# A change to a kernel

A Trainium2 kernel in raw Bass. Each change is traced through the code before it is run; then its result is given, and at the end why.

## The inputs

From the reference program:

~~~python
kernel_name = 'mk_lm_tower_d4_tok_ids768_r4_a88902'
~~~

The reference program's inputs, by name, type and shape:

~~~text
x: int32 [16, 128]
L0_tok_token_emb_table: float32 [119547, 192]
L0_tok_token_type_emb_table: float32 [2, 192]
L0_tok_full_position_emb_table: float32 [128, 192]
L0_attn_Wq: float32 [192, 192]
L0_attn_bq: float32 [192]
L0_attn_Wk: float32 [192, 192]
L0_attn_bk: float32 [192]
L0_attn_Wv: float32 [192, 192]
L0_attn_bv: float32 [192]
L0_ffn_router_w: float32 [16, 192]
L0_ffn_w1: float32 [192, 3072]
L0_ffn_w2: float32 [3072, 192]
L1_attn_norm_w: float32 [192]
L1_attn_norm_b: float32 [192]
L1_attn_in_w: float32 [768, 192]
L1_attn_conv_w: float32 [384, 4]
L1_attn_conv_b: float32 [384]
L1_attn_xproj_w: float32 [44, 384]
L1_attn_dt_w: float32 [384, 12]
L1_attn_dt_b: float32 [384]
L1_attn_A_log: float32 [384, 16]
L1_attn_D: float32 [384]
L1_attn_out_w: float32 [192, 384]
L1_ffn_Wr: float32 [8, 192]
L1_ffn_W1: float32 [8, 768, 192]
L1_ffn_b1: float32 [8, 768]
L1_ffn_W2: float32 [8, 192, 768]
L1_ffn_b2: float32 [8, 192]
L1_ffn_sW1: float32 [768, 192]
L1_ffn_sb1: float32 [768]
L1_ffn_sW2: float32 [192, 768]
L1_ffn_sb2: float32 [192]
L2_attn_w_qkv: float32 [576, 192]
L2_attn_b_qkv: float32 [576]
L2_attn_w_proj: float32 [192, 192]
L2_attn_b_proj: float32 [192]
L2_ffn_P: float32 [8, 192, 16]
L2_ffn_C: float32 [8, 64, 16]
L2_ffn_W1: float32 [8, 64, 16, 32]
L2_ffn_b1: float32 [8, 64, 32]
L2_ffn_W2: float32 [8, 64, 32, 16]
L2_ffn_b2: float32 [8, 64, 16]
L2_ffn_G1: float32 [128, 64]
L2_ffn_g1b: float32 [64]
L2_ffn_G2: float32 [64, 192]
L2_ffn_g2b: float32 [192]
L3_attn_w_qkv: float32 [192, 2304]
L3_attn_scale: float32 [12]
L3_attn_w_out: float32 [768, 192]
L3_attn_b_out: float32 [192]
L3_ffn_switch_w: float32 [192, 8]
L3_ffn_switch_b: float32 [8]
L3_ffn_w1: float32 [8, 192, 768]
L3_ffn_b1: float32 [8, 768]
L3_ffn_w2: float32 [8, 768, 192]
L3_ffn_b2: float32 [8, 192]
~~~

## The kernel

This version passes the check below. Parts that the changes do not touch are left out, as marked.

~~~python
from contextlib import ExitStack
import concourse.bass as bass
from concourse import mybir
F32 = mybir.dt.float32
BF16 = mybir.dt.bfloat16
I32 = mybir.dt.int32
U32 = mybir.dt.uint32
U8 = mybir.dt.uint8
I16 = mybir.dt.int16
BF16_ONE = 0x3F80
ALU = mybir.AluOpType
ACT = mybir.ActivationFunctionType
AX = mybir.AxisListType
P = 128
NB = 16
D = 192
DC = 96
NG = 4
GS = NB // NG
GT = GS * P
# ... lines 21 to 25 left out
class Chain:
    def __init__(self, eng, sem):
        self.eng, self.sem, self.base, self.n = eng, sem, 0, 0
    def round(self, i, per_round, before=0):
        assert self.n == before
        self.base, self.n = before + i * per_round, 0
        self.per_round = per_round
    def end_round(self, before=0):
        assert self.n == self.per_round, self.n
        self.n = before
    def after(self, rounds):
        self.base, self.n = rounds * self.per_round, 0
    def step(self, ins):
        self.n += 1
        ins.then_inc(self.sem, 1)
        self.eng.wait_ge(self.sem, self.base + self.n)
# ... lines 42 to 52 left out
    def sb(self, name, shape, dt=F32):
        return self.ctx.enter_context(self.nc.sbuf_tensor(f"{self.name}_{name}", shape, dt))
# ... lines 55 to 63 left out
def embed_stage(nc, m, a):
    with Stage(nc, "emb") as s:
# ... lines 66 to 72 left out
        base, second = s.sb("base", [P, NB, D]), s.sb("second", [P, NB, D])
# ... lines 74 to 77 left out
        q_turned = s.sb("q_turned", [DC, 2, NW], BF16)
        q_row = s.sb("q_row", [P, NW])
# ... lines 80 to 90 left out
        def _(sp):
# ... lines 92 to 100 left out
            sp.dma_start(m.q_turned, q_turned[:]).then_inc(q_out, 16)
            sp.dma_start(m.q_row, q_row[:]).then_inc(q_out, 16)
# ... lines 103 to 127 left out
        def _(act):
# ... lines 129 to 134 left out
            for c in range(2):
                last = nc.scalar.activation(q_turned[:, c, :], q_ps[c][0:DC, :], ACT.Copy)
            last.then_inc(q_kept, 1)
            act.wait_ge(q_rows, 1)
            nc.scalar.activation(q_row[:].rearrange("p (n t) -> p n t", n=2), row_ps[:, :, 0:4 * DC], ACT.Copy)\
# ... lines 140 to 145 left out
        def _(v):
# ... lines 147 to 164 left out
            for b in range(NB):
                last = nc.vector.scalar_tensor_tensor(base[:, b, :], types[:, 0, :], seg_is[:, 0, b:b + 1], pos[:],
                                                      ALU.mult, ALU.add)
            c.step(last)
            v.wait_ge(second_ready, 1)
            c.step(nc.vector.tensor_tensor(base[:], base[:], second[:], ALU.add))
# ... lines 171 to 177 stand in the diff
    c.step(nc.vector.tensor_tensor(work, work, var, ALU.mult))
    c.step(nc.vector.tensor_scalar(work, work, -0.5, 0.5, ALU.mult, ALU.add))
    c.step(nc.vector.tensor_tensor(work, work, rstd, ALU.mult))
    c.step(nc.vector.tensor_tensor(rstd, rstd, work, ALU.add))
def exp_steps(nc, c, x, n, p, bits):
    c.step(nc.vector.tensor_scalar(x, x, -87.0, None, ALU.max))
    c.step(nc.vector.tensor_scalar(n, x, 1.44269504, RND, ALU.mult, ALU.add))
    c.step(nc.vector.tensor_scalar(n, n, -RND, None, ALU.add))
    c.step(nc.vector.scalar_tensor_tensor(x, n, -LN2_HI, x, ALU.mult, ALU.add))
    c.step(nc.vector.scalar_tensor_tensor(x, n, -LN2_LO, x, ALU.mult, ALU.add))
    c.step(nc.vector.tensor_scalar(p, x, 1.0 / 5040, None, ALU.mult))
    for inverse in (720, 120, 24, 6, 2, 1):
        c.step(nc.vector.scalar_tensor_tensor(p, p, 1.0 / inverse, x, ALU.add, ALU.mult))
# ... lines 191 to 201 stand in the diff
        rstd = s.sb("rstd", [P, NB])
        turned = [s.psum(f"turned{i}", [P, 2, 512]) for i in range(RING)]
        route_ps = [s.psum(f"route_ps{i}", [P, 512]) for i in range(2)]
        if router is not None:
            wr = s.sb("wr", [DC if wide is None else P, 2, n_routes])
# ... lines 207 to 213 left out
        if gate is not None:
            gate.tiles(s, HB)
        block = s.block()
        def half(k):
            return slice(k * HB, (k + 1) * HB)
        @block.sync
        def _(sp):
            if router is not None:
                sp.dma_start(wr[:], a[router]).then_inc(w_in, 16)
# ... lines 223 to 227 left out
            for dst, array, done in ahead:
                sp.dma_start(dst, a[array] if isinstance(array, str) else array).then_inc(done, 16)
        @block.vector
        def _(v):
            c = Chain(v, dve)
            def spread(k):
# ... lines 234 to 242 stand in the diff
                c.step(nc.vector.tensor_tensor(var[:, at], stats[:, at, 2], stats[:, at, 5], ALU.add))
                c.step(nc.vector.tensor_tensor(apart[:, at], apart[:, at], apart[:, at], ALU.mult))
                c.step(nc.vector.tensor_scalar(var[:, at], var[:, at], 1.0 / D, LN_EPS, ALU.mult, ALU.add))
                c.step(nc.vector.scalar_tensor_tensor(var[:, at], apart[:, at], 0.25, var[:, at], ALU.mult, ALU.add))
                v.sem_inc(var_ready, 1)
# ... lines 248 to 256 left out
            def rows(g):
                at = slice(g * GS, (g + 1) * GS)
                for t in range(g * GS, g * GS + GS // 2):
                    last = nc.vector.tensor_scalar(m.xn[:, t, :], src[:, t, :], rstd[:, t:t + 1], shifted[:, t:t + 1],
# ... lines 261 to 282 left out
            if tail is not None:
                tail(v)
        @block.tensor
        def _(pe):
            def turn(g):
# ... lines 288 to 291 left out
                for t in range(g * GS, (g + 1) * GS):
                    at, x = slice(t % GS * P, (t % GS + 1) * P), m.xn[:, t, :]
                    bank = turned[g % RING]
                    if wide is None:
# ... lines 296 to 301 left out
            def routes(g):
# ... lines 303 to 305 left out
                for t in range(g * GS, (g + 1) * GS):
                    for c in range(2):
                        at = (t % GS) * n_routes
                        rows_c = DC if wide is None else (P, D - P)[c]
                        last = nc.tensor.matmul(route_ps[g % 2][:, at:at + n_routes],
                                                (m.xt if wide is None else wide)[0:rows_c, c, t * P:(t + 1) * P],
                                                wr[0:rows_c, c, :], start=(c == 0), stop=(c == 1))
                last.then_inc(routed, 1)
            if router is not None:
                pe.wait_ge(w_in, 16)
            for g in range(NG):
                turn(g)
                if router is not None and g:
                    routes(g - 1)
            if router is not None:
                routes(NG - 1)
        @block.scalar
        def _(act):
            def keep_logits(g):
                act.wait_ge(routed, g + 1)
                nc.scalar.activation(m.logits[:, g * GS:(g + 1) * GS, 0:n_routes],
                                     route_ps[g % 2][:, 0:GS * n_routes].rearrange("p (t e) -> p t e", e=n_routes),
# ... lines 328 to 331 left out
            def keep_cols(g):
                act.wait_ge(turned_ready, g + 1)
                if wide is None:
                    nc.scalar.activation(m.xt[:, :, g * GT:(g + 1) * GT], turned[g % RING][0:DC], ACT.Copy)\
                        .then_inc(cols_ready, 1)
                else:
                    cols = slice(g * GT, (g + 1) * GT)
                    nc.scalar.activation(wide[:, 0, cols], turned[g % RING][:, 0], ACT.Copy)
                    for row in (0, D - P):
                        last = nc.scalar.activation(wide[row:row + D - P, 1, cols], turned[g % RING][0:D - P, 1],
                                                    ACT.Copy)
                    last.then_inc(cols_ready, 1)
            def rows(g):
                act.wait_ge(scaled, g * GS // HB + 1)
                for t in range(g * GS + GS // 2, (g + 1) * GS):
                    last = nc.scalar.activation(m.xn[:, t, :], src[:, t, :], ACT.Identity, bias=shifted[:, t:t + 1],
# ... lines 348 to 352 left out
            for g in range(NG):
# ... lines 354 to 357 left out
                    for j in range(NG // 2, NG):
                        rows(j)
                if router is not None and g:
                    keep_logits(g - 1)
            if router is not None:
                keep_logits(NG - 1)
# ... lines 364 to 370 stand in the diff
        gain = s.sb("gain", [P, D])
        shift = s.sb("shift", [P, D])
        turned = [s.psum(f"turned{i}", [P, 2, 512]) for i in range(RING)]
        names = "w_in dve var_ready std_ready scaled second_ready std2_ready y_rows act_rows rows_ready turned_ready cols_ready"
        (w_in, dve, var_ready, std_ready, scaled, second_ready, std2_ready, y_rows, act_rows, rows_ready, turned_ready,
         cols_ready) = (s.sem(n) for n in names.split())
        block = s.block()
        def half(k):
            return slice(k * HB, (k + 1) * HB)
# ... lines 380 to 382 left out
        def _(sp):
            sp.dma_start(gain[:], a[affine[0]]).then_inc(w_in, 16)
            sp.dma_start(shift[:], a[affine[1]]).then_inc(w_in, 16)
            for dst, array, done in ahead:
# ... lines 387 to 389 left out
            for g in range(NG):
                pool.wait_ge(y_rows, g + 1)
                pool.wait_ge(act_rows, g + 1)
                nc.gpsimd.tensor_tensor(m.h[:, group(g)], m.h[:, group(g)], y[:, group(g)], ALU.add)
        @block.vector
        def _(v):
# ... lines 396 to 404 stand in the diff
                c.step(nc.vector.tensor_tensor(plain[:, at], stats[:, at, 2], stats[:, at, 5], ALU.add))
                c.step(nc.vector.tensor_tensor(apart[:, at], apart[:, at], apart[:, at], ALU.mult))
                c.step(nc.vector.tensor_scalar(plain[:, at], plain[:, at], 1.0 / D, None, ALU.mult))
                c.step(nc.vector.scalar_tensor_tensor(plain[:, at], apart[:, at], 0.25, plain[:, at], ALU.mult, ALU.add))
                c.step(nc.vector.tensor_scalar(var[:, at], plain[:, at], LN_EPS, None, ALU.add))
                v.sem_inc(var_ready, 1)
# ... lines 411 to 462 left out
        def _(act):
            def rows(g):
                act.wait_ge(scaled, g * GS // HB + 1)
# ... lines 466 to 482 left out
class Gate:
    def __init__(self, E, top, soft_first, bias=None, keep_probs=False, keep_rank=False):
        self.E, self.top, self.soft_first, self.bias = E, top, soft_first, bias
        self.keep_probs, self.keep_rank = keep_probs, keep_rank
    def tiles(self, s, n):
        E = self.E
        self.n = n
        self.top_v = s.sb("top_v", [P, n])
        self.e, self.rank, self.whole, self.part = (s.sb(x, [P, n, E]) for x in ("e", "rank", "whole", "part"))
        self.bits = s.sb("bits", [P, n, E], I32)
        self.work = s.sb("work", [P, n, E, E])
        self.bias_sb = s.sb("bias", [P, E])
    def rank_steps(self, nc, c, vals):
        E = self.E
        for e in range(E):
# ... lines 498 to 500 left out
            if e + 1 < E:
                last = nc.vector.tensor_tensor(self.work[:, :, e, e + 1:E], vals[:, :, e + 1:E],
                                               vals[:, :, e:e + 1].to_broadcast([P, self.n, E - 1 - e]), ALU.is_gt)
        c.step(last)
        c.step(nc.vector.tensor_reduce(self.rank[:], self.work[:], AX.X, ALU.add))
    def steps(self, nc, c, m, at):
        E, full = self.E, [P, self.n, self.E]
        lg, share, top_v, e, rank = m.logits[:, at, 0:E], m.gate[:, at, 0:E], self.top_v, self.e, self.rank
# ... lines 509 to 524 left out
        if self.keep_probs:
            c.step(nc.vector.tensor_reduce(m.prob_max[:, at], e[:], AX.X, ALU.max))
            c.step(nc.vector.tensor_copy(m.chosen[:, at], rank[:]))
        else:
            c.step(nc.vector.tensor_reduce(top_v[:], share, AX.X, ALU.add))
            c.step(nc.vector.reciprocal(top_v[:], top_v[:]))
# ... lines 531 to 536 stand in the diff
    first = [sum(tiles[:e]) for e in range(E)]
    owner = [e for e in range(E) for _ in range(tiles[e])]
    REST = D - P
    with Stage(nc, name) as s:
        ht = [s.sb(f"ht{i}", [P, GT]) for i in range(NHT)]
        up = [s.psum(f"up{i}", [P, 512]) for i in range(NUP)]
# ... lines 543 to 545 left out
        dn_ready, dn_added = s.sem("dn_ready"), s.sem("dn_added")
        dve = s.sem("dve")
        gate.tiles(s, HB)
# ... lines 549 to 555 left out
        def _(pe):
            def up_products(g, p):
                cols = slice(g * GT, (g + 1) * GT)
                for f in (2 * p, 2 * p + 1):
# ... lines 560 to 562 left out
                    nc.tensor.matmul(up[k % NUP][:], w1_sb[:, 0, f, :], wide[:, 0, cols], start=True, stop=False)
                for f in (2 * p, 2 * p + 1):
                    rows = slice(REST * (f % 2), REST * (f % 2 + 1))
                    nc.tensor.matmul(up[(g * NT + f) % NUP][:], w1_sb[rows, 1, f, :], wide[rows, 1, cols],
                                     start=False, stop=True).then_inc(up_ready, 1)
            def down_products(g, e):
                x = g * E + e
                pe.wait_ge(h_ready, g * NT + first[e] + tiles[e])
                if x >= 2:
                    pe.wait_ge(dn_added, x - 1)
# ... lines 573 to 588 left out
        def _(act):
            for g in range(NG):
                for f in range(NT):
                    k = g * NT + f
                    act.wait_ge(up_ready, k + 1)
                    if k >= NHT:
                        old = k - NHT
                        act.wait_ge(dn_ready, old // NT * E + owner[old % NT] + 1)
                    nc.scalar.activation(ht[k % NHT][:], up[k % NUP][:], func).then_inc(h_ready, 1)
        @block.vector
        def _(v):
            c = Chain(v, dve)
            c.step(nc.vector.memset(gate.work[:], 0.0))
            for k in range(2):
                gate.steps(nc, c, m, slice(k * HB, (k + 1) * HB))
            for g in range(NG):
                for e in range(E):
                    x = g * E + e
                    v.wait_ge(dn_ready, x + 1)
                    v.wait_ge(dn_added, x)
                    for t in range(g * GS, (g + 1) * GS):
# ... lines 610 to 615 stand in the diff
W1_COLS, W2_COLS = 2 * F3 * P, (F3 + 1) * D
XRING, ORING = 6, 4
EARLY = 2
XW = D + 1
def grouped_stage(nc, m, a, w):
    with Stage(nc, "gr") as s:
# ... lines 622 to 631 left out
        ahead = s.sb("ahead", [P, E3, NB], BF16)
        total = s.sb("total", [P, E3], BF16)
        n_tiles, ends, starts = (s.sb(n, [P, E3]) for n in ("n_tiles", "ends", "starts"))
# ... lines 635 to 653 left out
        (placed, tiles_known, counted, split, cleared, scattered, turned, kept_x,
         homed, w1_ready, w2_ready, up_ready, h_ready, dn_ready, o_ready, s_up, s_h, s_dn, s_added, dve) = (s.sem(n) for n in (
             "placed tiles_known counted split cleared scattered turned kept_x "
             "homed w1_ready w2_ready up_ready h_ready dn_ready o_ready s_up s_h s_dn s_added dve").split())
        rows_in = [s.sem(f"rows_in{i}") for i in range(XRING)]
        stored = [s.sem(f"stored{i}") for i in range(ORING)]
        back = [s.sem(f"back{b}") for b in range(NB)]
# ... lines 661 to 664 left out
        def _(sp):
# ... lines 666 to 674 left out
            for b in range(NB):
                sp.dma_start(brought[:, b], o_rows[b]).then_inc(back[b], 16)
# ... lines 677 to 716 left out
        def _(pe):
# ... lines 718 to 726 left out
            def shared_down(g):
                pe.wait_ge(s_h, F3 * (g + 1))
                for t in range(GS):
                    j = g * GS + t
                    if j >= 2:
                        pe.wait_ge(s_added, j - 1)
# ... lines 733 to 766 left out
            flat = [x[:].rearrange("p e t -> p (e t)") for x in (picked_bf, ahead)]
# ... lines 768 to 771 left out
            for g in range(EARLY):
# ... lines 773 to 775 left out
            shared_down(EARLY - 1)
            pe.wait_ge(s_added, GS * EARLY)
# ... lines 778 to 787 left out
            for g in range(EARLY, NG):
                shared_up(g)
                if g > EARLY:
# ... lines 791 to 793 left out
        def _(act):
# ... lines 795 to 803 left out
            for g in range(EARLY):
# ... lines 805 to 812 left out
            for g in range(EARLY, NG):
                keep_shared(g)
        @block.vector
        def _(v):
# ... lines 817 to 828 left out
            c.step(nc.vector.tensor_tensor(ahead[:], upto[:], picked[:], ALU.subtract))
# ... lines 830 to 835 left out
            c.step(nc.vector.tensor_tensor_scan(ends[:], m.ones[:, 0:E3], n_tiles[:], 0.0, ALU.mult, ALU.add))
            c.step(nc.vector.tensor_tensor(starts[:], ends[:], n_tiles[:], ALU.subtract))
# ... lines 838 to 847 left out
            c.step(nc.vector.tensor_tensor(past[:], along(tiles[:], 2, ids), along(ends[0:1, :], 1, ids), ALU.is_ge))
# ... lines 849 to 856 left out
            def add_shared(g):
                for t in range(GS):
                    j = g * GS + t
                    v.wait_ge(s_dn, j + 1)
                    nc.vector.scalar_tensor_tensor(m.h[:, j, :], dn[j % 2][:, 0:D], 0.2, m.h[:, j, :],
                                                   ALU.mult, ALU.add).then_inc(s_added, 1)
# ... lines 863 to 875 left out
            for g in range(EARLY):
# ... lines 877 to 880 left out
                    keep_x(i + 1)
                if i:
                    keep_o(i - 1)
            keep_o(NT3 - 1)
            for b in range(NB):
                v.wait_ge(back[b], 16)
# ... lines 887 to 894 stand in the diff
KEY_OF = (0, 0, 1)
RET_GROUPS = (4, 4, 4, 2, 2)
def retention_stage(nc, m, w, scratch):
    ends = [sum(RET_GROUPS[:i + 1]) - 1 for i in range(len(RET_GROUPS))]
    with Stage(nc, "ret") as s:
        wq, wk, wkv, bq, bk, bkv, decay, mean_w, w_in = (w.wq, w.wk, w.wkv, w.bq, w.bk, w.bkv, w.decay, w.mean_w,
# ... lines 901 to 909 left out
        back = s.sb("back", [P, NB, D])
# ... lines 911 to 920 left out
        def batches(i):
            return slice(ends[i] + 1 - RET_GROUPS[i], ends[i] + 1)
        @block.sync
        def _(sp):
            for i in range(len(ends)):
                sp.wait_ge(normed, i + 1)
                for b in range(NB)[batches(i)]:
                    sp.dma_start(scratch[b:b + 1].rearrange("b h s d -> s (b h) d"), o[:, b]).then_inc(stored, 16)
                sp.wait_ge(stored, 16 * (ends[i] + 1))
                sp.dma_start(back[:, batches(i), :], scratch[batches(i)].rearrange("b h s d -> b (h s d)")
                             .rearrange("b (s e) -> s b e", e=D)).then_inc(back_in, 16)
        @block.tensor
        def _(pe):
# ... lines 934 to 970 left out
            def turn(b):
                pe.wait_ge(ot_kept, b + 1)
                pe.wait_ge(o_added, b)
                pe.wait_ge(mean_kept, sum(e <= b - 1 for e in ends))
                pe.wait_ge(eps_added, sum(e <= b - 2 for e in ends))
# ... lines 976 to 983 left out
            def variances(i):
                n = RET_GROUPS[i] * H0
                pe.wait_ge(rsq_ready, i + 1)
                pe.wait_ge(o_added, min(ends[i] + 2, NB))
# ... lines 988 to 992 left out
            for b in range(NB):
                scores(b)
                if b - 1 in ends:
                    means(ends.index(b - 1))
                if b - 2 in ends:
                    variances(ends.index(b - 2))
# ... lines 999 to 1004 left out
            means(len(ends) - 1)
            variances(len(ends) - 1)
        @block.scalar
        def _(act):
# ... lines 1009 to 1027 left out
            for b in range(NB):
                if b - 2 in ends:
                    roots(ends.index(b - 2))
# ... lines 1031 to 1033 left out
            roots(len(ends) - 1)
        @block.vector
        def _(v):
# ... lines 1037 to 1056 left out
            def sums(i):
                n = RET_GROUPS[i]
                v.wait_ge(o_added, ends[i] + 1)
                nc.vector.tensor_reduce(rs[:, 0:n], o[:, batches(i)], AX.X, ALU.add).then_inc(rs_ready, 1)
            def centre(i):
                n = RET_GROUPS[i]
                heads = [P, n, H0, HD0]
                x, part = o[:, batches(i)], sq[:, 0:n]
# ... lines 1065 to 1071 left out
            def scaled(i):
                n = RET_GROUPS[i]
                heads = [P, n, H0, HD0]
                x = o[:, batches(i)]
                spread = o_ps[:, 432:432 + n * H0].rearrange("p (b h) -> p b h", h=H0)
                v.wait_ge(var_ready, i + 1)
                nc.vector.tensor_scalar(var[:, 0:n], spread, LN_EPS, None, ALU.add).then_inc(eps_added, 1)
                v.wait_ge(std_ready, i + 1)
                c.step(nc.vector.reciprocal(inv[:, 0:n], std[:, 0:n]))
                newton_steps(nc, c, inv[:, 0:n], var[:, 0:n], std[:, 0:n])
# ... lines 1082 to 1088 stand in the diff
            v.wait_ge(w_in, 128)
            biased(0)
            for b in range(NB):
                decayed(b)
                if b - 1 in ends:
                    centre(ends.index(b - 1))
                if b - 2 in ends:
                    scaled(ends.index(b - 2))
                if b - 4 in ends:
                    add_back(ends.index(b - 4))
                if b + 1 < NB:
                    biased(b + 1)
                gather(b)
                if b in ends:
                    sums(ends.index(b))
# ... lines 1104 to 1112 stand in the diff
E7, F7 = 8, 6
N_ABOVE = 3
def switch_stage(nc, m, a):
    with Stage(nc, "sw") as s:
        w1 = s.sb("w1", [P, 2, E7 * F7, P])
        w2 = s.sb("w2", [P, E7 * F7, D])
        b1 = s.sb("b1", [P, E7 * F7])
        b2 = s.sb("b2", [P, E7, D])
        base = s.sb("base", [P, E7])
# ... lines 1122 to 1126 left out
        wide = s.sb("wide", [P, NB * D])
        above = [wide[:].bitcast(BF16)[:, i * T:(i + 1) * T] for i in range(N_ABOVE)]
# ... lines 1129 to 1140 left out
        y = wide[:].rearrange("p (t d) -> p t d", d=D)
# ... lines 1142 to 1145 left out
        HB = NB // 2
# ... lines 1147 to 1159 left out
        def _(sp):
# ... lines 1161 to 1163 left out
            sp.dma_start(base[:], a["slot_base"]).then_inc(consts_in, 16)
# ... lines 1165 to 1186 left out
        def _(pool):
            nc.gpsimd.memset(zero[:], 0.0).then_inc(zeroed, 1)
            for b in range(NB):
                pool.wait_ge(placed, b // HB + 1)
# ... lines 1191 to 1200 left out
        def _(pe):
            nc.tensor.transpose(col_ps[0:NB, 0:P], m.prob_max[:], m.ident[:]).then_inc(turned, 1)
            pe.wait_ge(zeroed, 1)
            for k in range(2):
                nc.tensor.matmul(cnt_ps[k][:, 0:HB * E7], m.ones[0:SLOT_P, :], zero[:, 0:HB * E7], start=True,
                                 stop=False)
            for i in range(2 * NB):
                k, j = divmod(i, NB)
                pe.wait_ge(compared, i + 1)
                for t in range(HB):
                    at = (k * HB + t) * P
                    last = nc.tensor.matmul(cnt_ps[k][:, t * E7:(t + 1) * E7], above[i % N_ABOVE][:, at:at + P],
                                            route[:, j, :], start=False,
                                            stop=(j == NB - 1 and t == HB - 1))
# ... lines 1215 to 1269 left out
        def _(v):
# ... lines 1271 to 1275 left out
            c.step(nc.vector.tensor_tensor(count[:], m.chosen[:], along(base[:], 1, full), ALU.mult))
            c.step(nc.vector.tensor_reduce(start[:], count[:], AX.X, ALU.add))
            v.wait_ge(key_in, 16)
            def compare(i):
# ... lines 1280 to 1283 left out
                lo, hi, at = k * HB * P, (k + 1) * HB * P, j * P
# ... lines 1285 to 1294 left out
            def place(k):
                at = slice(k * HB, (k + 1) * HB)
                chosen = m.chosen[:, at, :]
                v.wait_ge(counted, (k + 1) * NB)
                c.step(nc.vector.tensor_tensor(count[:, at].rearrange("p t e -> p (t e)"), cnt_ps[k][:, 0:HB * E7],
# ... lines 1300 to 1359 left out
NSP = 2 * QP
# ... lines 1361 to 1371 left out
    def step(self, ins):
        self.need(self.mark(ins))
# ... lines 1374 to 1390 left out
def split_w1(nc, v, w, h):
    x, part = w.w1[:, h], [p[:, h] for p in w.w1_part]
    base = 3 * h
    v.wait_ge(w.w1_in[h], 16)
    nc.vector.tensor_copy(part[0], x).then_inc(w.split_own, 1)
    v.wait_ge(w.split_own, base + 1)
    nc.vector.tensor_tensor(x, x, part[0], ALU.subtract).then_inc(w.split_own, 1)
    v.wait_ge(w.split_own, base + 2)
    nc.vector.tensor_copy(part[1], x).then_inc(w.split_own, 1)
    v.wait_ge(w.split_own, base + 3)
    nc.vector.tensor_tensor(part[2], x, part[1], ALU.subtract).then_inc(w.w1_split, 1)
def codes_stage(nc, m, a, w):
    with Stage(nc, "cod") as s:
# ... lines 1404 to 1416 left out
        wt = [s.sb(f"wt{i}", [P, 2 * NSP, GT], BF16) for i in range(2)]
# ... lines 1418 to 1454 left out
        def _(sp):
            for dst, src in ((sel_z[:].bitcast(I16), "sel_z"),
                             (sel_g[:].bitcast(I16), "sel_g"), (b2, "S_b2"), (b2d[:], "S_b2d"), (b1[:], "S_b1"), (w2[:], "S_w2"),
                             (g1[:], "S_g1"), (g1b[:], "S_g1b"), (g2[:], "S_g2")):
                sp.dma_start(dst, a[src]).then_inc(w_in, 16)
# ... lines 1460 to 1489 left out
        def _(pe):
# ... lines 1491 to 1549 left out
            def unit(g, k, j):
# ... lines 1551 to 1561 left out
                nc.tensor.matmul(gate[j][:], sel_g[:, code, :], wt[g % 2][:, 2 * (QP * (k // HT) + j) + half, :],
                                 start=True, stop=True).then_inc(gate_ready, 1)
            def down(step):
                g, k = step // STEPS, step % STEPS
                half = k // HT
                if k % HT == 0:
                    pe.wait_ge(comb_kept, step // HT)
                    for q in range(2 * NPART):
                        for j in range(QP):
                            n = 2 * (QP * half + j) + q % 2
                            nc.tensor.matmul(comb[32 * j:32 * j + 32, :], b2_part[q // 2][:, n, :],
                                             wt[g % 2][:, n, :], start=(q == 0), stop=False)
# ... lines 1574 to 1639 left out
        def _(act):
            def keep(n, dst, src, func=ACT.Copy, bias=0.0):
                act.wait_ge(misc_ready, n + 1)
                nc.scalar.activation(dst, src, func, bias=bias).then_inc(misc_kept, 1)
            def keep_first(n, dst, src):
                act.wait_ge(first_ready, n + 1)
                nc.scalar.activation(dst, src(first_bank[n % len(first_bank)]), ACT.Copy).then_inc(first_kept, 1)
# ... lines 1647 to 1650 left out
            def turned_to(g, t):
                return wt[g % 2][:, :, t * P:(t + 1) * P]
# ... lines 1653 to 1875 left out
def s_l2ffn(nc, m, a):
    with Stage(nc, "codw") as s:
# ... lines 1878 to 1886 left out
        norm_stage(nc, m, a, "n5", ahead=[
            (w.w1[:, 0], a["S_w1"][:, 0], w.w1_in[0]), (w.proj[:], "S_proj", w.p_in), (w.codes[:], "S_codes", w.p_in),
            (w.sel_w[:].bitcast(I16), "sel_w", w.p_in), (w.w1[:, 1], a["S_w1"][:, 1], w.w1_in[1])],
            tail=lambda v: split_w1(nc, v, w, 0))
# ... lines 1891 to 1915 left out
def mamba_stage(nc, m, w):
    NIT = ROUNDS_M * DS
    with Stage(nc, "mam") as s:
        in_w, conv_w, conv_b, xproj, dt_w, dt_b = w.in_w, w.conv_w, w.conv_b, w.xproj, w.dt_w, w.dt_b
        decay, skip, out_w, pick, w_in = w.decay, w.skip, w.out_w, w.pick, w.w_in
# ... lines 1921 to 1990 left out
        def _(pool):
# ... lines 1992 to 2011 left out
            for r in range(ROUNDS_M):
                for n in range(DS):
# ... lines 2014 to 2024 left out
                    if r + 1 < ROUNDS_M:
                        late = 3 if r % 2 else 0
                        if n == 6 + late:
                            c_residue(r + 1)
                        if n == 9 + late:
# ... lines 2030 to 2036 left out
        def _(pe):
# ... lines 2038 to 2101 left out
            for r in range(ROUNDS_M):
                g, odd = r // 2, r % 2
                base = uses_before(r)
                for n in range(DS):
                    it = r * DS + n
                    if r + 1 < ROUNDS_M:
                        late = 3 if odd else 0
                        if odd and 1 <= n < 4:
                            misc_turn(base + IN_AT + n - 1)
                            in_product(g + 1, n - 1, misc[:], misc_ready)
                        if 1 + late <= n < 4 + late:
                            misc_turn(conv_use(r) + n - 1 - late)
                            conv(r + 1, n - 1 - late, misc[:], misc_ready)
                        if n == 4 + late:
                            misc_turn(conv_use(r) + MC)
                            project(r + 1, misc[:], misc_ready)
                        if 5 + late <= n < 8 + late:
                            misc_turn(conv_use(r) + MC + 1 + n - 5 - late)
                            to_dt(r + 1, n - 5 - late, misc[:], misc_ready)
                        if not odd and 8 <= n < 11:
                            misc_turn(base + Z_USE + n - 8)
                            in_product(g, MC + n - 8, misc[:], misc_ready)
                        if not odd and g and 11 <= n < 13:
                            misc_turn(base + OUT_USE + n - 11)
# ... lines 2126 to 2137 left out
        def _(act):
# ... lines 2139 to 2191 left out
            for r in range(ROUNDS_M):
                odd, base = r % 2, uses_before(r)
                for n in range(DS):
# ... lines 2195 to 2197 left out
                    if r + 1 < ROUNDS_M:
                        late = 3 if odd else 0
                        if odd and 1 <= n < 4:
                            keep_pre(n - 1, misc[:], misc_ready, misc_kept, base + IN_AT + n - 1)
                        if 1 + late <= n < 4 + late:
                            keep_u(r + 1, n - 1 - late, misc[:], misc_ready, misc_kept, conv_use(r) + n - 1 - late)
                        if n == 4 + late:
                            keep_dbl(r + 1, misc[:], misc_ready, misc_kept, conv_use(r) + MC)
                        if 5 + late <= n < 8 + late:
                            keep_dt(r + 1, n - 5 - late, misc[:], misc_ready, misc_kept,
                                    conv_use(r) + MC + 1 + n - 5 - late)
                        if n == 7 + late:
                            mid_c(r + 1)
                        if n == 8 + late:
                            act.wait_ge(misc_kept, conv_use(r) + 2 * MC + 1)
                            exp_of_soft(r + 1)
                        if n == 9 + late:
                            log_of_soft(r + 1)
                        if not odd and 8 <= n < 11:
                            keep_z(n - 8, base + Z_USE + n - 8)
        @block.vector
        def _(v):
# ... lines 2220 to 2259 left out
            for r in range(ROUNDS_M):
                for n in range(DS):
# ... lines 2262 to 2271 left out
                    if r + 1 < ROUNDS_M:
                        late = 3 if r % 2 else 0
                        if n == 11 + late - r % 2:
                            to_delta(r + 1)
                        if n == 12 + late - r % 2:
# ... lines 2277 to 2282 left out
def s_l1attn(nc, m, a):
    with Stage(nc, "mamw") as s:
# ... lines 2285 to 2291 left out
        w.w_in = s.sem("w_in")
        twice_normed_stage(nc, m, a, "n2", ("M_norm_w", "M_norm_b"), ahead=[
# ... lines 2294 to 2306 left out
def attention_stage(nc, m, a, w):
    BH = 3
    with Stage(nc, "att") as s:
        wq, wk, wv, wo, bo, scale, diag, w_in = w.wq, w.wk, w.wv, w.wo, w.bo, w.scale, w.diag, w.w_in
# ... lines 2311 to 2323 left out
        wide = s.psum("wide", [P, 4, 512])
# ... lines 2325 to 2370 left out
        def _(pe):
            def q_and_k(b):
# ... lines 2373 to 2376 left out
                for n, wqk in enumerate((wq, wk)):
                    for i in range(HP):
                        for c in range(2):
                            last = nc.tensor.matmul(wide[:, 2 * n + i // BH, (i % BH) * P:(i % BH + 1) * P],
# ... lines 2381 to 2393 left out
            def dots(b):
                pe.wait_ge(qk_copied, b + 1)
                for n in range(4):
                    nc.tensor.matmul(wide[:, n, 0:BH * P], m.ident[:], diag[:].rearrange("p i t -> p (i t)"),
                                     start=True, stop=False)
                for i in range(HP):
                    for j in range(2):
                        rows = slice(HD3 * j, HD3 * (j + 1))
                        nc.tensor.matmul(wide[:, 2 * j + i // BH, (i % BH) * P:(i % BH + 1) * P],
# ... lines 2403 to 2406 left out
            def turn(b):
                pe.wait_ge(probs_ready, b + 1)
                pe.wait_ge(dots_ready, min(b + 4, NB))
                for n in range(H3):
                    last = nc.tensor.transpose(wide[:, n // BH, (n % BH) * P:(n % BH + 1) * P], probs[b % 2][:, n, :],
# ... lines 2412 to 2449 left out
        def _(act):
            def keep_qkv(b):
                act.wait_ge(q_ready, b + 1)
                for i in range(HP):
                    nc.scalar.activation(q[:, i, :], wide[:, i // BH, (i % BH) * P:(i % BH + 1) * P], ACT.Copy,
                                         scale=scale[:, i:i + 1])
                nc.scalar.activation(k_sb[:].rearrange("p (n i) t -> p n (i t)", n=2), wide[:, 2:4, 0:BH * P],
# ... lines 2457 to 2460 left out
            def keep_dots(b):
# ... lines 2462 to 2465 left out
                nc.scalar.activation(neg[b % NRING][:].rearrange("p (n i) t -> p n (i t)", n=4), wide[:, :, 0:BH * P],
# ... lines 2467 to 2480 left out
            def keep_turned(b):
                act.wait_ge(pt_ready, b + 1)
                nc.scalar.activation(pt[:].rearrange("p (n i) t -> p n (i t)", n=4), wide[:, :, 0:BH * P], ACT.Copy)\
# ... lines 2484 to 2562 left out
def s_l3attn(nc, m, a):
    with Stage(nc, "attw") as s:
# ... lines 2565 to 2568 left out
        w.w_in = s.sem("w_in")
        norm_stage(nc, m, a, "n6", ahead=[
# ... lines 2571 to 2592 left out
def quant_qkv_stage(nc, m, a, z):
    N, NACC = NQ8 // 2, 3
    with Stage(nc, "qq") as s:
# ... lines 2596 to 2615 left out
        def _(pe):
# ... lines 2617 to 2624 left out
            def products(t):
# ... lines 2626 to 2628 left out
                for n in range(2):
                    for c in range(2):
                        last = nc.tensor.matmul(acc[t % NACC][:, n, 0:N], xt[t % 2][:, c, :],
                                                z.wt[:, c, n * N:(n + 1) * N], start=(c == 0), stop=(c == 1))
# ... lines 2633 to 2648 left out
        def _(v):
# ... lines 2650 to 2658 left out
            c.step(nc.vector.tensor_scalar(z.acc_row[:], z.w_row[:, 0:NQ8], x_scale[:, 0:1], None, ALU.mult))
# ... lines 2660 to 2690 left out
def quant_heads_stage(nc, m, a, z):
    NH, W = H0, HG * P
    with Stage(nc, "qh") as s:
# ... lines 2694 to 2829 left out
        def _(v):
# ... lines 2831 to 2857 left out
            def rest(b):
# ... lines 2859 to 2887 left out
            for b in range(NB):
# ... lines 2889 to 2891 left out
                rest(b)
# ... lines 2893 to 2895 left out
def quant_out_stage(nc, m, a, z):
    with Stage(nc, "qo") as s:
# ... lines 2898 to 2906 left out
        w_in, maxed, shared, c8_ready, turned, copied, multiplied, summed, dve = (
            s.sem(n) for n in "w_in maxed shared c8_ready turned copied multiplied summed dve".split())
# ... lines 2909 to 2917 left out
        def _(pe):
# ... lines 2919 to 2926 left out
            def products(t):
# ... lines 2928 to 2931 left out
                for c in range(2):
                    last = nc.tensor.matmul(acc[g % 2][:, t % GS, 0:D], ct[t % 2][:, c, :], z.wt[:, c, NQ8:NW],
# ... lines 2934 to 2949 left out
        def _(v):
# ... lines 2951 to 2963 left out
            c.step(nc.vector.tensor_scalar(out_row[:], z.w_row[:, NQ8:NW], s_ctx[:, 0:1], None, ALU.mult))
# ... lines 2965 to 2976 left out
def s_l2attn(nc, m, a):
    with Stage(nc, "quant") as s:
        z = Quant()
        z.x_int = s.sb("x_int", [P, NB, D], BF16)
        z.wt = s.sb("wt", [DC, 2, NW], BF16)
        z.w_row = s.sb("w_row", [P, NW])
        z.acc_row, z.bias_row, z.requant_row = (s.sb(n, [P, NQ8]) for n in ("acc_row", "bias_row", "requant_row"))
        z.qkv = s.sb("qkv", [P, NB, NQ8])
        z.ctx = s.sb("ctx", [P, NB, D])
# ... lines 2986 to 2992 stand in the diff
        quant_out_stage(nc, m, a, z)
def consts():
    import numpy as np
    i = np.arange(P)
    c = {
# ... lines 2998 to 3018 left out
        for at in C_ROWS:
# ... lines 3020 to 3022 left out
    for name, which in (("sel_z", 0), ("sel_w", 1)):
# ... lines 3024 to 3034 left out
    for E in (8, 16):
        t = (np.arange(E)[None, :] < np.arange(E)[:, None]).astype(np.float32)
        c[f"tie{E}"] = np.broadcast_to(t, (P, E, E)).copy()
    return c
def layout(x):
# ... lines 3040 to 3068 left out
    def split_rows(w):
        rest = np.concatenate([w[P:], w[P:]], 0)
        return np.stack([w[:P], rest], 1)
    L["L0_router"] = split_rows(x["L0_ffn_router_w"].T)
# ... lines 3073 to 3133 left out
    for at in C_ROWS:
# ... lines 3135 to 3147 left out
def s_l3ffn(nc, m, a):
    norm_stage(nc, m, a, "n7", router="L3_router", n_routes=8, gate=Gate(8, 1, True, bias="L3_rb", keep_probs=True))
    switch_stage(nc, m, a)
def s_embed(nc, m, a):
    embed_stage(nc, m, a)
def s_l0attn(nc, m, a):
    with Stage(nc, "retw") as s:
        w = Loads()
        w.wq, w.wk = s.sb("wq", [DC, 2, HG * P]), s.sb("wk", [DC, 2, KG * P])
        w.wkv = s.sb("wkv", [DC, 2, 2 * D])
# ... lines 3158 to 3164 stand in the diff
        retention_stage(nc, m, w, m.scratch)
def s_l0ffn(nc, m, a):
    tiles = [1] * 8 + [2] * 8
    with Stage(nc, "x1w") as s:
# ... lines 3169 to 3175 stand in the diff
    with Stage(nc, "grw") as s:
        w = Loads()
        w.w1 = s.sb("w1", [KX, E3, W1_COLS])
        w.w2 = s.sb("w2", [P, E3, W2_COLS])
        w.sw1, w.sw2 = s.sb("sw1", [DC, 2, F3, P]), s.sb("sw2", [P, F3, D])
# ... lines 3181 to 3185 left out
        norm_stage(nc, m, a, "n3", router="L1_router", n_routes=8, gate=Gate(8, 2, False, keep_rank=True), ahead=[
# ... lines 3187 to 3196 left out
def tower(nc, a, out, stages):
    m = Held()
    m.out = out
    with Stage(nc, "held") as s:
        m.h = s.sb("h", [P, NB, D])
        m.xw = s.sb("xw", [P, NB, XW])
        m.xn = m.xw[:, :, 0:D]
        m.xt = s.sb("xt", [DC, 2, T])
        m.ident = s.sb("ident", [P, P])
        m.ones = s.sb("ones", [P, P])
        m.bf_ident = s.sb("bf_ident", [P, P], BF16)
        m.logits = s.sb("logits", [P, NB, 16])
# ... lines 3209 to 3214 stand in the diff
        m.q_turned = nc.dram_tensor("q_turned", [DC, 2, NW], BF16).ap()
        m.q_row = nc.dram_tensor("q_row", [P, NW], F32).ap()
        m.slot_scratch = nc.dram_tensor("slot_scratch", [NT3 * P, XW], F32).ap()
        m.home_scratch = nc.dram_tensor("home_scratch", [2 * T + NT3 * P, D], F32).ap()
        m.key_scratch = nc.dram_tensor("key_scratch", [NB, P], F32).ap()
        for stage in stages:
# ... lines 3221 to 3233 left out
~~~

## The check

Each version is built for the chip and then run in the instruction-level simulator with its race detector on. The run must end, and the outputs must be finite and agree with the reference within bounds. A version can fail by a data race, a semaphore race, a deadlock, NaN or inf, wrong values, a read of memory that it has not written, or a refusal by the build. The simulator fills memory that was never written with NaN and refuses most reads of bytes that still belong to an earlier tile.

## Change 1, to the kernel above

~~~diff
--- before.py
+++ after.py
@@ -171,7 +171,8 @@
             for g in range(NG):
                 at = slice(g * GS, (g + 1) * GS)
                 v.wait_ge(rows_in[g], 16 * GS)
-                last = nc.vector.tensor_tensor(m.h[:, at], m.h[:, at], base[:, at], ALU.add)
+                c.step(nc.vector.tensor_tensor(m.h[:, at], m.h[:, at], base[:, at], ALU.add))
+                last = row_stats(nc, m, g * GS, (g + 1) * GS)
             c.step(last)
 def newton_steps(nc, c, rstd, var, work):
     c.step(nc.vector.tensor_tensor(work, rstd, rstd, ALU.mult))
@@ -191,11 +192,11 @@
     c.step(nc.vector.tensor_scalar(bits, n, float(1 << 23), float(127 << 23), ALU.mult, ALU.add))
     c.step(nc.vector.scalar_tensor_tensor(x, p, 1.0, bits.bitcast(F32), ALU.add, ALU.mult))
 def norm_stage(nc, m, a, name, src=None, router=None, n_routes=0, affine=None, add_src=False, ahead=(), gate=None,
-               wide=None, tail=None):
+               wide=None, tail=None, carried=False):
     src = m.h if src is None else src
     HB, RING = NB // 2, 3
     with Stage(nc, name) as s:
-        stats = s.sb("stats", [P, NB, 6])
+        stats = m.stats if carried else s.sb("stats", [P, NB, 6])
         mean, apart, shifted = (s.sb(n, [P, NB]) for n in ("mean", "apart", "shifted"))
         var = s.sb("var", [P, NB])
         std = s.sb("std", [P, NB])
@@ -234,9 +235,10 @@
                 at = half(k)
                 if add_src:
                     c.step(nc.vector.tensor_tensor(m.h[:, at], m.h[:, at], src[:, at], ALU.add))
-                for t in range(k * HB, (k + 1) * HB):
-                    last = nc.vector.bn_stats(stats[:, t, :], src[:, t, :])
-                c.step(last)
+                if not carried:
+                    for t in range(k * HB, (k + 1) * HB):
+                        last = nc.vector.bn_stats(stats[:, t, :], src[:, t, :])
+                    c.step(last)
                 even, odd = stats[:, at, 1], stats[:, at, 4]
                 c.step(nc.vector.tensor_tensor(apart[:, at], even, odd, ALU.subtract))
                 c.step(nc.vector.tensor_tensor(mean[:, at], even, odd, ALU.add))
@@ -364,7 +366,7 @@
 def twice_normed_stage(nc, m, a, name, affine, ahead=()):
     HB, RING = NB // 2, 3
     with Stage(nc, name) as s:
-        stats = s.sb("stats", [P, NB, 6])
+        stats = m.stats
         mean, apart, shifted, var, std, rstd, plain, second, std2, rstd2 = (
             s.sb(n, [P, NB]) for n in "mean apart shifted var std rstd plain second std2 rstd2".split())
         y = s.sb("y", [P, NB, D])
@@ -396,9 +398,6 @@
             c = Chain(v, dve)
             def spread(k):
                 at = half(k)
-                for t in range(k * HB, (k + 1) * HB):
-                    last = nc.vector.bn_stats(stats[:, t, :], m.h[:, t, :])
-                c.step(last)
                 even, odd = stats[:, at, 1], stats[:, at, 4]
                 c.step(nc.vector.tensor_tensor(apart[:, at], even, odd, ALU.subtract))
                 c.step(nc.vector.tensor_tensor(mean[:, at], even, odd, ALU.add))
@@ -531,6 +530,10 @@
             c.step(nc.vector.tensor_tensor(share, share, along(top_v[:], 2, full), ALU.mult))
 class Loads:
     pass
+def row_stats(nc, m, t0, t1):
+    for t in range(t0, t1):
+        last = nc.vector.bn_stats(m.stats[:, t, :], m.h[:, t, :])
+    return last
 def experts_stage(nc, m, a, name, tiles, func, w1_sb, w2_sb, w_in, wide, gate):
     E, NT, NUP, NHT = len(tiles), sum(tiles), 4, 28
     AHEAD, HB = NT // 2, NB // 2
@@ -610,6 +613,9 @@
                         last = nc.vector.scalar_tensor_tensor(m.h[:, t, :], dn[x % 2][:, t % GS, 0:D],
                                                               m.gate[:, t, e:e + 1], m.h[:, t, :], ALU.mult, ALU.add)
                     last.then_inc(dn_added, 1)
+                v.wait_ge(dn_added, (g + 1) * E)
+                last = row_stats(nc, m, g * GS, (g + 1) * GS)
+            c.step(last)
 E3, F3 = 8, 6
 NT3 = 2 * NB + E3
 KX = DC + 1
@@ -887,8 +893,13 @@
                 for k in range(2):
                     c.step(nc.vector.scalar_tensor_tensor(m.h[:, b, :], brought[:, b, k], share[k][:, b:b + 1],
                                                           m.h[:, b, :], ALU.mult, ALU.add))
+                if b < GS * EARLY:
+                    row_stats(nc, m, b, b + 1)
             for g in range(EARLY, NG):
                 add_shared(g)
+                v.wait_ge(s_added, GS * (g + 1))
+                last = row_stats(nc, m, g * GS, (g + 1) * GS)
+            c.step(last)
 H0, HD0 = 12, 16
 HG, HJ = 3, 4
 KG = 2
@@ -1082,7 +1093,8 @@
                 nc.vector.tensor_tensor(x, x, along(inv[:, 0:n], 3, heads), ALU.mult).then_inc(normed, 1)
             def add_back(i):
                 v.wait_ge(back_in, 16 * (i + 1))
-                nc.vector.tensor_tensor(m.h[:, batches(i), :], m.h[:, batches(i), :], back[:, batches(i), :], ALU.add)
+                return nc.vector.tensor_tensor(m.h[:, batches(i), :], m.h[:, batches(i), :], back[:, batches(i), :],
+                                               ALU.add)
             for x in kv:
                 last = nc.vector.memset(x[:, 2 * D:], 0.0)
             last.then_inc(padded, 1)
@@ -1104,9 +1116,13 @@
             last = len(ends) - 1
             centre(last)
             scaled(last)
-            for i in range(len(ends)):
-                if ends[i] + 4 >= NB:
-                    add_back(i)
+            late = [i for i in range(len(ends)) if ends[i] + 4 >= NB]
+            rest = batches(late[0]).start
+            row_stats(nc, m, 0, rest)
+            for i in late:
+                c.step(add_back(i))
+                at = batches(i)
+                c.step(row_stats(nc, m, at.start, at.stop))
 CAP = int(1.25 * T / 8)
 SLOT_P, SLOT_T = 108, 3
 SLOTS = SLOT_P * SLOT_T
@@ -2986,7 +3002,7 @@
         z.s_qkv, z.x0, z.neg_x0, z.x0_15, z.half, z.inv_x0 = (
             s.sb(n, [P, 1]) for n in ("s_qkv", "x0", "neg_x0", "x0_15", "half", "inv_x0"))
         z.b_row, z.w_in = s.sb("b_row", [P, NQ8]), s.sem("w_in")
-        norm_stage(nc, m, a, "n4", ahead=((z.wt[:], m.q_turned, z.w_in), (z.w_row[:], m.q_row, z.w_in),
+        norm_stage(nc, m, a, "n4", carried=True, ahead=((z.wt[:], m.q_turned, z.w_in), (z.w_row[:], m.q_row, z.w_in),
                                           (z.b_row[:], "Q_b", z.w_in)))
         quant_qkv_stage(nc, m, a, z)
         quant_heads_stage(nc, m, a, z)
@@ -3158,7 +3174,7 @@
         w.bq, w.bk, w.bkv = s.sb("bq", [P, HG]), s.sb("bk", [P, KG]), s.sb("bkv", [P, 2 * D])
         w.decay, w.mean_w = s.sb("decay", [P, P]), s.sb("mean_w", [P, P])
         w.w_in = s.sem("w_in")
-        norm_stage(nc, m, a, "n0", ahead=[
+        norm_stage(nc, m, a, "n0", carried=True, ahead=[
             (x[:], n, w.w_in) for x, n in ((w.wq, "L0_wq"), (w.bq, "L0_bq"), (w.wk, "L0_wk"), (w.bk, "L0_bk"),
                                            (w.wkv, "L0_wkv"), (w.bkv, "L0_bkv"), (w.decay, "decay"),
                                            (w.mean_w, "mean_w"))])
@@ -3169,7 +3185,7 @@
         w1_sb, w2_sb = s.sb("w1", [P, 2, sum(tiles), P]), s.sb("w2", [P, sum(tiles), D])
         wide = s.sb("wide", [P, 2, T])
         w_in = s.sem("w_in")
-        norm_stage(nc, m, a, "n1", router="L0_router", n_routes=16, wide=wide,
+        norm_stage(nc, m, a, "n1", router="L0_router", n_routes=16, wide=wide, carried=True,
                    ahead=((w1_sb[:], "L0_w1", w_in), (w2_sb[:], "L0_w2", w_in)))
         experts_stage(nc, m, a, "x1", tiles, ACT.Gelu_apprx_tanh, w1_sb, w2_sb, w_in, wide, Gate(16, 8, True))
 def s_l1ffn(nc, m, a):
@@ -3209,6 +3225,7 @@
         m.gate = s.sb("gate", [P, NB, 16])
         m.prob_max = s.sb("prob_max", [P, NB])
         m.chosen = s.sb("chosen", [P, NB, 8])
+        m.stats = s.sb("stats", [P, NB, 6])
         m.scratch = nc.dram_tensor("heads_scratch", [NB, H0, P, HD0], F32).ap()
         m.b_scratch = nc.dram_tensor("b_scratch", [2, 2 * DS, MT], F32).ap()
         m.gate_scratch = nc.dram_tensor("gate_scratch", [2, 2, HT, ET, QD, GT], F32).ap()
~~~

### Trace

1. Hunks in order.
 - embed: the add into `m.h[:, at]` becomes a `c.step`, and `row_stats` writes `m.stats` for four rows.
 - `norm_stage`: gains `carried`; `stats` becomes `m.stats` and the `bn_stats` block with its step is skipped.
 - `twice_normed_stage`: always uses `m.stats`; its `bn_stats` block goes.
 - `row_stats`: new; reads `m.h[:, t, :]`, writes `m.stats[:, t, :]`, returns the last instruction.
 - experts: per group, a wait on `dn_added`, then `row_stats`; one step after the loop.
 - grouped: `row_stats` for rows 0 to 7 in the `b` loop, and for groups 2 and 3 after a wait on `s_added`; one step.
 - retention: `add_back` returns its instruction; the late groups are stepped and statistics added.
 - callers n4, n0, n1: `carried=True`. tower: `m.stats` of `[P, NB, 6]`.

2. Who writes the statistics each norm reads? n0 follows embed, n1 follows retention, n2 (`twice_normed_stage`) follows experts, n4 follows the grouped stage. Each of these four gained `row_stats`. n3, n5, n6 and n7 do not pass `carried` and keep a local `stats`. The name `m.stats` is made in `tower` before `for stage in stages`, so it exists before every stage body. The order of `stages` itself is not printed; the layer names l0attn, l0ffn, l1attn, l1ffn, l2attn give it.

3. embed loop. For g=0, `at` is 0:4: wait on `rows_in[0]` at 64, add, `c.step` increments and waits, so `m.h[:, 0:4]` has landed before `bn_stats` on rows 0 to 3. The Trainium skill's vector engine page says the DRAIN does not make a same-engine read-after-write safe without a semaphore; the step supplies one here. For g=3, rows 12 to 15, the same. The four `bn_stats` of g=0 carry no increment, but later steps on this in-order queue follow them, and the final `c.step(last)` waits for the last one. `base` was completed by the earlier `c.step(... second ...)`. Covered rows: 0 to 15.

4. Shapes and operands. `bn_stats` output is `[P, 6]` F32 in SBUF, input `[P, 192]` F32 in SBUF: the same form the removed blocks used, `stats[:, t, :]` from `src[:, t, :]`. `src` is `m.h` for n0, n1 and n4, as none passes `src` or `add_src`. Could a carried norm with `add_src` have changed `m.h` after the statistics? No carried call sets it.

5. `spread` in the carried norm. Its first instruction is now `tensor_tensor(apart, even, odd)` reading `m.stats`. Nothing before it in this stage waits, so the order must come from the stage before. Each producer ends its statistics with `c.step(...)`, whose `eng.wait_ge` is on the vector queue itself; the reader is on the same queue afterwards. That orders the pair even without a barrier between stages. The chain count is one lower per half; `dve` is fed to `Chain(v, dve)` and other engines use `var_ready`, `scaled` and the like, with `v.sem_inc(var_ready, 1)` still after the steps. The removed block held no other wait.

6. `twice_normed_stage`. The same first reader, same-queue step in experts. Could `m.h` change between the statistics and their use? Pool adds `y` into `m.h` only after `y_rows` and `act_rows`, and `y` is made from the rows normalised with these statistics. The values stay those of the stage's input.

7. experts. Say E=16, GS=4. At g=0 the e loop gives x=0 to 15, each ending in `last.then_inc(dn_added, 1)`, so 16 after the group; the new wait is `(0+1)*16 = 16`: met by increments already issued on this queue. At g=3 it is 64, again the total. The last increment comes from t=3 of e=15, and earlier rows' writes precede it in order, as `v.wait_ge(dn_added, x)` already assumes. Then rows 4g to 4g+3 are read. The next trip waits `dn_added` at 16, already true, and writes other rows. `last` is reassigned to `bn_stats` only after the `then_inc`; in the next group it is set anew. The step after the loop has a plain instruction with no earlier increment. No cycle: PE's `dn_added` wait of x-1 gets no later producer than before, only some delay.

8. grouped, rows 0 to 7. EARLY=2, so GS*EARLY=8. For b=0: two `c.step` adds into `m.h[:, 0, :]`, the second waited, then `row_stats(0, 1)`. Is row b final there? Rows 0 to 7 get their shared part in groups 0 and 1; PE waits on `s_added` at `GS * EARLY` before the following work, and `add_shared(g)` in the tail covers only 2 and 3. The early calls sit in lines left out, but that PE wait needs their eight increments, and the `back` rows depend on PE work past it. Row 7 likewise.

9. grouped, rows 8 to 15. `add_shared(2)` handles j=8 to 11, bringing `s_added` from 8 to 12; the new wait is `4*3 = 12`. g=3: 16. So the read of `m.h[:, 8:12]` is after the add landed. Their `brought` part was stepped before. PE frees `dn` on `s_added` j-1, and the new wait counts only increments of vector instructions issued before it, so it can delay PE but closes no cycle. The final step closes groups 0 to 3 by order.

10. retention. `ends` is 3, 7, 11, 13, 15. In-loop `add_back` runs at b=7, 11, 15 for i=0, 1, 2. `late` takes ends+4 >= 16: 13 and 15, so i=3, 4; `rest` is `batches(3).start` = 12. `row_stats(0, 12)` reads rows 8 to 11, written by `add_back(2)` at b=15 with no increment of its own. Is that a race? After it on the queue come `sums(4)`, `centre(4)` and `scaled(4)`; in `scaled`, `c.step(nc.vector.reciprocal(...))` and the steps of `newton_steps` each wait for a later vector instruction to complete. The vector queue is strict FIFO by the Trainium skill's PSUM page, and a held result behind a later completion is the form `last` uses throughout. The read is ordered.

11. Late groups. i=3: wait `back_in` 64, add rows 12 and 13, step, `row_stats(12, 14)`, step. i=4: wait 80, rows 14 and 15, the same. SP's `back_in` increments hang on `normed`, already issued by `scaled(4)`, so nothing is circular. The returned `tensor_tensor` has one increment only. Whether this chain uses `round` is in lines left out; the added steps come after all earlier ones.

12. Reuse of `m.stats`: n0 reads it, and retention's vector queue overwrites it later, after n0's chained steps. n1 and experts stand likewise.

13. Space: 16*6*4 = 384 bytes per partition more in every stage. The stage totals cannot be formed from the printed lines, and the growth is small.

14. Weighing: the riskiest new access is `row_stats(nc, m, 0, rest)` reading rows that the unstepped `add_back(2)` wrote; the `c.step(nc.vector.reciprocal(...))` in `scaled(last)` closes it. The rest of the doubt lies in space and unseen chain bookkeeping. A pass is expected.

Verdict before the run: it passes the check (chance of passing: 88 in 100).

### Result

The version passed the check.

## Why change 1 passed

A near version failed with a data race:

~~~text
RaceCondition: Single-core race (core 0)
READ(held_h) without proper synchronization with prior op WRITE(held_h) which is DVE instruction #267, but this READ is only synchronized with DVE instructions through #253.
Prior Instruction I-1919 : DVE TensorTensor wait:S[ret_back_in]>=64 out=[dt.float32@held_h_set+2304:[[3072, 128], [1, 384]]] in=[dt.float32@held_h_set+2304:[[3072, 128], [1, 384]], dt.float32@ret_back_set+2304:[[3072, 128], [1, 384]]] op=AluOpType.add 
Current Instruction I-1920 : DVE BNStats out=[dt.float32@held_stats_set+72:[[96, 128], [1, 6]]] in=[dt.float32@held_h_set+2304:[[3072, 128], [1, 192]]] 
~~~

From that version to this one:

~~~diff
--- before.py
+++ after.py
@@ -1094,5 +1094,6 @@
             def add_back(i):
                 v.wait_ge(back_in, 16 * (i + 1))
-                nc.vector.tensor_tensor(m.h[:, batches(i), :], m.h[:, batches(i), :], back[:, batches(i), :], ALU.add)
+                return nc.vector.tensor_tensor(m.h[:, batches(i), :], m.h[:, batches(i), :], back[:, batches(i), :],
+                                               ALU.add)
             for x in kv:
                 last = nc.vector.memset(x[:, 2 * D:], 0.0)
@@ -1120,5 +1121,5 @@
             row_stats(nc, m, 0, rest)
             for i in late:
-                add_back(i)
+                c.step(add_back(i))
                 at = batches(i)
                 c.step(row_stats(nc, m, at.start, at.stop))
~~~

The place most easily broken is the late pair in `retention_stage`, where a vector add is followed at once by a vector read of the same rows. For i=3, `add_back(3)` waits for `back_in` at 64 and writes rows 12 and 13 of `m.h`; `row_stats` then reads row 12. `c.step(add_back(i))` attaches an increment to the add and makes the vector queue wait for it before `bn_stats` is issued.

The near version has a bare `add_back(i)`. Its message names exactly this pair: I-1919 writes `held_h_set+2304` (12 × 192, length 384, two rows) after `ret_back_in` >= 64, and I-1920, BNStats, reads the first 192 elements. The read was synchronized only through #253, while the add is #267. Returning the instruction and stepping it are the only differences.

Rows 0 to 11 need no step of their own: after `add_back(2)` at b=15, the steps in `scaled(last)` wait on later vector instructions before `row_stats(nc, m, 0, rest)`.

The deciding rule is that queue order on the vector engine does not make a read after a write safe. The message applies it, and the skill's vector engine page states it for trn2.

The trace in hindsight. Step 11 decided it: "add rows 12 and 13, step" is the order whose loss the near version's message reports. Step 14 ranks rows 8 to 11 as the riskiest access, whereas the near version broke on row 12; the closure given for rows 8 to 11 still holds.

Step 13 is false: "384 bytes per partition more in every stage". The size is right, 16 × 6 × 4, but n0, n1, n2 and n4 drop a local `stats` of the same size, so they do not grow.

Steps 8, 11 and partly 6 rested on left-out lines: the early `add_shared` calls, the retention chain's set-up, and how `y` is made. The pass settles those doubts for the simulator, and the space doubt for the build.

To carry over. When a statistics read is moved directly behind the vector instruction that writes its rows, check that the write's completion is waited for before the read, by its own step, by a wait on a later vector instruction or by an explicit drain; sharing the queue is not enough.
